# Router logits on the Scalar engine: one quad parked by a copy, both exponentials taken together

A Trainium2 kernel in raw Bass, reviewed for correctness before it was run.

## The reference

~~~python
import numpy as np
import jax
import jax.numpy as jnp
def _softmax(x, axis=-1):
    return jax.nn.softmax(x, axis=axis)
def _gelu(x):
    return jax.nn.gelu(x, approximate=True)
def _silu(x):
    return jax.nn.silu(x)
def _sigmoid(x):
    return jax.nn.sigmoid(x)
def _layernorm(x, axis=-1, eps=1e-05):
    m = jnp.mean(x, axis=axis, keepdims=True)
    v = jnp.var(x, axis=axis, keepdims=True)
    return (x - m) / jnp.sqrt(v + eps)
def _scatter_add(tgt, idx, src, axis=0):
    return tgt.at[idx].add(src)
def _segment_sum(src, seg, n):
    return jax.ops.segment_sum(src, seg, n)
kernel_name = 'mk_seq_postln_d1_jaxref_r8_e9314e'
def setup_inputs(seed: int=0):
    np.random.seed(seed)
    _w = jnp.asarray
    def _L0_attn_setup():
        import jax, jax.numpy as jnp
        import numpy as np
        CHUNK = 64
        HEADS = 16
        def _chunk_mask(T, cs):
            idx = jnp.arange(T)
            blk = idx // cs * cs
            qb = blk[:, None]
            kb = blk[None, :]
            masked = (qb >= kb) & (idx[None, :] - idx[:, None] - 2 * (kb - qb) >= 1)
            return masked
        key = jax.random.key(seed)
        ks = jax.random.split(key, 6)
        B, T, C = (2, 256, 128)
        w = 0.02
        return {'x': jax.random.normal(ks[0], (B, T, C), jnp.float32), 'Wq': jax.random.normal(ks[1], (C, C), jnp.float32) * w, 'bq': jnp.zeros((C,), jnp.float32), 'Wk': jax.random.normal(ks[2], (C, C), jnp.float32) * w, 'bk': jnp.zeros((C,), jnp.float32), 'Wv': jax.random.normal(ks[3], (C, C), jnp.float32) * w, 'bv': jnp.zeros((C,), jnp.float32), 'Wo': jax.random.normal(ks[4], (C, C), jnp.float32) * w, 'bo': jnp.zeros((C,), jnp.float32), 'attn_scale': jnp.full((1,), 1.0 / np.sqrt(C // HEADS), jnp.float32)}
    _L0_attn_in = _L0_attn_setup()
    def _L0_ffn_setup():
        import jax, jax.numpy as jnp
        import numpy as np
        H = 128
        I = 64
        E = 32
        TOP_K = 6
        N_GROUP = 8
        TOPK_GROUP = 4
        SCALE = 2.5
        N_SHARED = 2
        SI = I * N_SHARED
        B, S = (2, 128)
        key = jax.random.key(seed)
        ks = jax.random.split(key, 8)
        x = jax.random.normal(ks[0], (B, S, H), jnp.float32)
        gate_weight = jax.random.normal(ks[1], (E, H), jnp.float32) * 0.02
        e_score_correction_bias = jax.random.normal(ks[2], (E,), jnp.float32) * 0.01
        experts_gate_up = jax.random.normal(ks[3], (E, 2 * I, H), jnp.float32) * 0.02
        experts_down = jax.random.normal(ks[4], (E, H, I), jnp.float32) * 0.02
        shared_gate_w = jax.random.normal(ks[5], (SI, H), jnp.float32) * 0.02
        shared_up_w = jax.random.normal(ks[6], (SI, H), jnp.float32) * 0.02
        shared_down_w = jax.random.normal(ks[7], (H, SI), jnp.float32) * 0.02
        return {'x': x, 'gate_weight': gate_weight, 'e_score_correction_bias': e_score_correction_bias, 'experts_gate_up': experts_gate_up, 'experts_down': experts_down, 'shared_gate_w': shared_gate_w, 'shared_up_w': shared_up_w, 'shared_down_w': shared_down_w}
    _L0_ffn_in = _L0_ffn_setup()
    _d = {'L0_attn_x': _L0_attn_in['x'], 'L0_attn_Wq': _L0_attn_in['Wq'], 'L0_attn_bq': _L0_attn_in['bq'], 'L0_attn_Wk': _L0_attn_in['Wk'], 'L0_attn_bk': _L0_attn_in['bk'], 'L0_attn_Wv': _L0_attn_in['Wv'], 'L0_attn_bv': _L0_attn_in['bv'], 'L0_attn_Wo': _L0_attn_in['Wo'], 'L0_attn_bo': _L0_attn_in['bo'], 'L0_attn_attn_scale': _L0_attn_in['attn_scale'], 'L0_ffn_gate_weight': _L0_ffn_in['gate_weight'], 'L0_ffn_e_score_correction_bias': _L0_ffn_in['e_score_correction_bias'], 'L0_ffn_experts_gate_up': _L0_ffn_in['experts_gate_up'], 'L0_ffn_experts_down': _L0_ffn_in['experts_down'], 'L0_ffn_shared_gate_w': _L0_ffn_in['shared_gate_w'], 'L0_ffn_shared_up_w': _L0_ffn_in['shared_up_w'], 'L0_ffn_shared_down_w': _L0_ffn_in['shared_down_w']}
    _x0 = _d['L0_attn_x']
    _d['L0_attn_x'] = jax.random.normal(jax.random.fold_in(jax.random.key(seed), 1), (2, 1024, 128), dtype=_x0.dtype)
    del _x0
    return _d
def reference(L0_attn_x, L0_attn_Wq, L0_attn_bq, L0_attn_Wk, L0_attn_bk, L0_attn_Wv, L0_attn_bv, L0_attn_Wo, L0_attn_bo, L0_attn_attn_scale, L0_ffn_gate_weight, L0_ffn_e_score_correction_bias, L0_ffn_experts_gate_up, L0_ffn_experts_down, L0_ffn_shared_gate_w, L0_ffn_shared_up_w, L0_ffn_shared_down_w):
    def _L0_attn_ref(x, Wq, bq, Wk, bk, Wv, bv, Wo, bo, attn_scale):
        import jax, jax.numpy as jnp
        import numpy as np
        CHUNK = 64
        HEADS = 16
        def _chunk_mask(T, cs):
            idx = jnp.arange(T)
            blk = idx // cs * cs
            qb = blk[:, None]
            kb = blk[None, :]
            masked = (qb >= kb) & (idx[None, :] - idx[:, None] - 2 * (kb - qb) >= 1)
            return masked
        B, T, C = x.shape
        H = HEADS
        D = C // H
        q = (x @ Wq.T + bq).reshape(B, T, H, D)
        k = (x @ Wk.T + bk).reshape(B, T, H, D)
        v = (x @ Wv.T + bv).reshape(B, T, H, D)
        scores = jnp.einsum('bqhd,bkhd->bhqk', q, k) * attn_scale[0]
        mask = _chunk_mask(T, CHUNK)
        scores = jnp.where(mask[None, None], -jnp.inf, scores)
        attn = jax.nn.softmax(scores, axis=-1)
        out = jnp.einsum('bhqk,bkhd->bqhd', attn, v).reshape(B, T, C)
        return out @ Wo.T + bo
    def _L0_ffn_ref(x, gate_weight, e_score_correction_bias, experts_gate_up, experts_down, shared_gate_w, shared_up_w, shared_down_w):
        import jax, jax.numpy as jnp
        import numpy as np
        H = 128
        I = 64
        E = 32
        TOP_K = 6
        N_GROUP = 8
        TOPK_GROUP = 4
        SCALE = 2.5
        N_SHARED = 2
        SI = I * N_SHARED
        B, S = (2, 128)
        b, s, h = x.shape
        xf = x.reshape(-1, h)
        T = xf.shape[0]
        logits = xf.astype(jnp.float32) @ gate_weight.astype(jnp.float32).T
        scores = jax.nn.sigmoid(logits)
        sfc = scores + e_score_correction_bias[None, :]
        gs = E // N_GROUP
        group_scores = sfc.reshape(T, N_GROUP, gs).max(axis=-1)
        _, gidx = jax.lax.top_k(group_scores, TOPK_GROUP)
        gmask = jnp.zeros((T, N_GROUP), bool).at[jnp.arange(T)[:, None], gidx].set(True)
        smask = jnp.repeat(gmask, gs, axis=1)
        masked = jnp.where(smask, sfc, 0.0)
        _, topk_idx = jax.lax.top_k(masked, TOP_K)
        tw = jnp.take_along_axis(scores, topk_idx, axis=1)
        tw = tw / (tw.sum(-1, keepdims=True) + 1e-20)
        tw = (tw * SCALE).astype(xf.dtype)
        combine = jnp.zeros((T, E), xf.dtype).at[jnp.arange(T)[:, None], topk_idx].add(tw)
        def expert_step(acc, inp):
            gu, dn, c = inp
            g = xf @ gu[:I].T
            u = xf @ gu[I:].T
            o = jax.nn.silu(g) * u @ dn.T
            return (acc + c[:, None] * o, None)
        routed, _ = jax.lax.scan(expert_step, jnp.zeros_like(xf), (experts_gate_up, experts_down, combine.T))
        sh = jax.nn.silu(xf @ shared_gate_w.T) * (xf @ shared_up_w.T)
        shared_out = sh @ shared_down_w.T
        return (routed + shared_out).reshape(b, s, h)
    x = L0_attn_x
    x = _layernorm(x + _L0_attn_ref(x, L0_attn_Wq, L0_attn_bq, L0_attn_Wk, L0_attn_bk, L0_attn_Wv, L0_attn_bv, L0_attn_Wo, L0_attn_bo, L0_attn_attn_scale), axis=-1)
    x = _layernorm(x + _L0_ffn_ref(x, L0_ffn_gate_weight, L0_ffn_e_score_correction_bias, L0_ffn_experts_gate_up, L0_ffn_experts_down, L0_ffn_shared_gate_w, L0_ffn_shared_up_w, L0_ffn_shared_down_w), axis=-1)
    return x
_drawn_inputs = setup_inputs
def setup_inputs(seed=0):
    import zlib
    import numpy as np
    out = dict(_drawn_inputs(seed))
    spreads = {'L0_attn_bq': (0.0, 0.8),
     'L0_attn_bk': (0.0, 0.8),
     'L0_attn_bv': (0.0, 0.384),
     'L0_attn_bo': (0.0, 0.1)}
    factors = {'L0_attn_Wq': 8.0,
     'L0_attn_Wk': 8.0,
     'L0_attn_Wv': 8.0,
     'L0_ffn_gate_weight': 8.0,
     'L0_ffn_e_score_correction_bias': 8.0,
     'L0_ffn_experts_gate_up': 8.0,
     'L0_ffn_experts_down': 8.0,
     'L0_ffn_shared_gate_w': 8.0,
     'L0_ffn_shared_up_w': 8.0,
     'L0_ffn_shared_down_w': 8.0}
    for name, (base, spread) in spreads.items():
        noise = np.random.default_rng([zlib.crc32(name.encode()), seed]).standard_normal(out[name].shape)
        drawn = base * np.exp(spread * noise) if base else spread * noise
        out[name] = jnp.asarray(drawn.astype(out[name].dtype))
    for name, factor in factors.items():
        out[name] = (out[name] * factor).astype(out[name].dtype)
    return out
~~~

## The kernel before

This version passed the check below.

Parts that the change does not touch are left out, as marked.

~~~python
import concourse.bass as bass
from concourse import mybir
from concourse.alu_op_type import AluOpType as ALU
from contextlib import ExitStack
P = 128
B, T, C = 2, 1024, 128
HEADS, D = 16, 8
CHUNK = 64
E, I, TOP_K = 32, 64, 6
N_GROUP, TOPK_GROUP = 8, 4
ROUTE_SCALE = 2.5
EPS = 1e-5
BANK = 512
NTOK = B * T
NT = NTOK // P
NC = NTOK // BANK
KT = T // P
HG = 4
GPB = HEADS // HG
NG = B * GPB
STRIP = P // HG
NS = 3
NPAIR = E // 2
WIDE_G = N_GROUP + 8 - TOPK_GROUP
WIDE_E = E + 8 - TOP_K
NU = NPAIR + 1
ROWS_QK = 48
MROW = 96
K_MAX = 72
K_EXP = MROW + 3
ONES = float.fromhex("0x1.007f000000000p+0")
def max_units():
    units = []
    for qt in range(KT - 1, -1, -1):
        n = T - P * qt
        for part, (k0, m) in enumerate([(P * qt, min(n, BANK)), (P * qt + BANK, n - BANK)]):
            if m <= 0:
                continue
            per = BANK // m if BANK % m == 0 else 1
            for j in range(0, HG, per):
                units.append(([(j + a, qt, k0, m, a * m) for a in range(per)], m, part))
    return units
def exp_units():
    units = []
    for kt in range(KT - 1, -1, -1):
# ... lines 46 to 48 left out
        elif 2 * n > BANK:
            per, stride = 2, BANK
        else:
            per, stride = 4, n
        units += [(kt, j, per, stride) for j in range(0, HG, per)]
    return units
MAXU, EXPU = max_units(), exp_units()
NM = len(MAXU) + 1
NE = len(EXPU)
EXPS_UP_TO = {kt: sum(u[0] >= kt for u in EXPU) for kt in range(KT)}
PIECE = 256
PIECES = [(kt, c0) for kt in range(KT - 1, -1, -1) for c0 in range(0, P * (kt + 1), PIECE)]
NV = len(PIECES)
PIECES_UP_TO = {kt: sum(p[0] >= kt for p in PIECES) for kt in range(KT)}
UPPER_DONE = PIECES_UP_TO[KT // 2]
HALF = KT // 2
PLACE = {kt: ((KT - 1 - kt) % 2, 0) if kt >= HALF else ((HALF - 1 - kt) // 2, (HALF - 1 - kt) % 2 * BANK)
         for kt in range(KT)}
PLACE_FROM = {kt: (0, kt + 2) if kt >= HALF else (0, HALF + 1 - PLACE[kt][0]) for kt in range(KT - 2)}
PLACE_FROM.update({KT - 1: (-1, HALF - 2), KT - 2: (-1, 0)})
QUAD = 4
TAIL = ([("out", 0, t) for t in range(QUAD)] + [("turn", 0, 0), ("proj", 0, 0)]
        + [("out", 1, t) for t in range(QUAD)] + [("turn", 1, 0), ("x1T", 0, 0), ("proj", 1, 0), ("logit", 0, 0),
                                                  ("x1T", 1, 0), ("logit", 1, 0), ("comb", 0, 0), ("comb", 1, 0)])
COMB = TAIL.index(("comb", 0, 0))
TAIL_AT = dict(zip([*range(1, 15), 19, 21, 31, 32], range(len(TAIL))))
NORM_AT = (8, 15)
ROUTER_AT, ROUTER_SLICES = 22, 8
LAST = -3e38
def attention_order():
    ev, mm, vv = ([(g, n) for g in range(NG) for n in range(k)] for k in (NE, NM, NV))
    hop, rows_latency, load = 240, 4500, 6000
    LEAD = 1.5
# ... lines 82 to 86 left out
    i = {"e": 0, "m": 0, "v": 0, "t": 0}
    lag = {"out": 800, "turn": 900, "proj": 1100, "x1T": 1500, "logit": 700, "comb": 0}
    streams = {"e": ev, "m": mm, "v": vv, "t": tt}
    def run_act(until):
# ... lines 91 to 100 left out
    def ready_e():
        k = i["e"]
        g, n = ev[k]
        kt = EXPU[n][0]
        out = max(m_done.get((g, NM - 1), 1e18) + rows_latency, x_done.get(ev[k - 2], 1e18) if k >= 2 else 0)
        pg, pk = PLACE_FROM[kt]
        if g + pg >= 0:
# ... lines 108 to 110 left out
    def ready_m():
        k = i["m"]
        g, n = mm[k]
        if k / NM - i["e"] / NE > LEAD and i["e"] < len(ev):
            return 1e18
        out = m_done.get(mm[k - 2], 1e18) if k >= 2 else 0
        if n == NM - 1:
            out = max(out, m_done[g, n - 1] + 2 * hop)
# ... lines 119 to 121 left out
    def ready_v():
        g, n = vv[i["v"]]
        kt, c0 = PIECES[n]
        out = x_done.get((g, EXPS_UP_TO[kt] - 1), 1e18) + (1200 if n + 1 == PIECES_UP_TO[kt] else 0)
        if kt == KT - 1:
            out = max(out, copied.get((g - 1, c0 // BANK), 1e18))
        return out
    def ready_t():
        return tail_ready if i["m"] == len(mm) else 1e18
    while any(i[k] < len(s) for k, s in streams.items()):
        run_act(t)
# ... lines 133 to 135 left out
        if not now and act_todo and min(c[0] for c in ready) > min(max(a[3], act) for a in act_todo):
            run_act(min(max(a[3], act) for a in act_todo))
            continue
        when, _, k = min(now, key=lambda c: c[1]) if now else min(ready)
        t = max(t, when)
        if k == "e":
# ... lines 142 to 146 left out
        elif k == "m":
            g, n = mm[i[k]]
            if n < NM - 1:
                cells, m, part = MAXU[n]
                t += len(cells) * (m + P * (part == 0)) / 2.4
                dve = max(dve, t + hop) + len(cells) * m / 0.96 + 70
            else:
                t += P / 2.4
                dve = max(dve, t + hop) + 1000
            m_done[g, n] = dve
            tail_ready = dve
        elif k == "t":
            kind, q, _ = TAIL[i[k]]
            if kind == "x1T":
                masks_before.append(sum(x_done.get((g, EXPS_UP_TO[kt] - 1), 1e18) <= t - 1500
                                        for g in range(NG) for kt in range(KT)))
            t += {"proj": 900, "logit": 400, "comb": 250}.get(kind, 250)
            tail_ready = t + lag[kind]
            if kind == "proj":
                x1_ready = t + 3500
            if TAIL[i[k] + 1][0] == "x1T":
                tail_ready = max(tail_ready, x1_ready)
            if kind in ("turn", "x1T", "logit", "comb"):
                act_todo.append(("t", 0, i[k], t + hop, 500))
        else:
            g, n = vv[i[k]]
            kt, c0 = PIECES[n]
# ... lines 174 to 183 left out
def build(nc, a, out):
    f32, bf16, f32r = mybir.dt.float32, mybir.dt.bfloat16, mybir.dt.float32r
    u32 = mybir.dt.uint32
    ACT, AX = mybir.ActivationFunctionType, mybir.AxisListType
    ctx = ExitStack()
    with ctx:
        def sb(name, shape, dt):
            return ctx.enter_context(nc.sbuf_tensor(name, shape, dt))
        def sem(name):
            return ctx.enter_context(nc.semaphore(name))
# ... lines 194 to 197 left out
        bq, bk, bqs = (sb(n, [P, 1], f32) for n in ("bq", "bk", "bqs"))
        scale = sb("scale", [P, 1], f32)
        ones = sb("ones", [1, P], f32)
        bob, ebias = sb("bob", [P, C], f32), sb("ebias", [P, E], f32)
# ... lines 202 to 218 left out
        with ExitStack() as early:
            def first(name, shape, dt):
                return early.enter_context(nc.sbuf_tensor(name, shape, dt))
            xT, V = first("xT", [P, NTOK], f32), first("V", [P, NT, C], f32)
            wq, wk, wv, bvr = (first(n, [P, C], f32) for n in ("wq", "wk", "wv", "bvr"))
            first("filler", [P, 4 * C], f32)
            probs = first("probs", [P, 2, HG * T], f32)
        x1hi, x1lo = (sb(n, [P, NTOK], f32r) for n in ("x1hi", "x1lo"))
        att, attT = (sb(n, [P, QUAD * C], f32) for n in ("att", "attT"))
# ... lines 228 to 236 left out
        def piece_of(n):
            at[0] += n
            return work[:, at[0] - n:at[0]]
        sc, sfc, comb, ex = (piece_of(KT * E) for _ in range(4))
        comb3 = comb.rearrange("p (t e) -> p t e", e=E)
        gs, g_rest = (piece_of(KT * WIDE_G).rearrange("p (t g) -> p t g", g=WIDE_G) for _ in range(2))
# ... lines 243 to 245 left out
        combT = rows_q[0:E, NS - 1, :].bitcast(f32)
        comb_rows = rows_k[:, NS - 1, :].bitcast(f32).rearrange("p (s t) -> p s t", t=BANK)
        CB = HG * T // 2 // BANK
        ps = ctx.enter_context(nc.psum_tensor("ps", [P, 8 * BANK], f32))
        def bank(n, cols=BANK, at=0):
            return ps[:, n * BANK + at:n * BANK + at + cols]
        wq_loaded = sem("wq_loaded")
        proj_loaded = sem("proj_loaded")
        xT_loaded = [sem(f"xT_loaded_{n}") for n in range(NC)]
        ones_set = sem("ones_set")
        attn_consts_loaded = sem("attn_consts_loaded")
        tail_consts_loaded = sem("tail_consts_loaded")
        comb_stored = [sem(f"comb_stored_{n}") for n in range(NC)]
        comb_rows_loaded = [sem(f"comb_rows_loaded_{n}") for n in range(CB)]
        unit_loaded = [sem("unit_loaded_0"), sem("unit_loaded_1")]
        bq_scaled = sem("bq_scaled")
        proj_done = sem("proj_done")
        proj_copied = sem("proj_copied")
        split_steps = sem("split_steps")
        parts_ready = sem("parts_ready")
        parts_stored = [sem("parts_stored_0"), sem("parts_stored_1")]
        v_projected = sem("v_projected")
        v_ready = sem("v_ready")
        slot0_cleared = sem("slot0_cleared")
        slots_cleared = sem("slots_cleared")
        rows_loaded = [sem(f"rows_loaded_{n}") for n in range(NS)]
        max_rows_loaded = [sem(f"max_rows_loaded_{n}") for n in range(NS)]
        max_scores = sem("max_scores")
        max_read = sem("max_read")
        max_joined = sem("max_joined")
        max_split_steps = sem("max_split_steps")
        max_split = sem("max_split")
        exp_scores = sem("exp_scores")
        exps_ready = sem("exps_ready")
        values_ready = sem("values_ready")
        values_used = sem("values_used")
        output_copied = [sem("output_copied_0"), sem("output_copied_1")]
        unit_split_steps = sem("unit_split_steps")
        out_by_token = sem("out_by_token")
        sums_inverted = sem("sums_inverted")
        out_by_channel = sem("out_by_channel")
        projected = sem("projected")
        x_biased = sem("x_biased")
        consts_set = sem("consts_set")
        stats_ready = sem("stats_ready")
        moments_ready = sem("moments_ready")
        var_ready = sem("var_ready")
        rstd_ready = sem("rstd_ready")
        x1_normed = sem("x1_normed")
        x1_by_channel = sem("x1_by_channel")
        x1_high = sem("x1_high")
        gate_split = sem("gate_split")
        logits_ready = sem("logits_ready")
        router_steps = sem("router_steps")
        comb_ready = sem("comb_ready")
        comb_by_expert = sem("comb_by_expert")
        gates_ready, ups_ready = sem("gates_ready"), sem("ups_ready")
        silu_ready = sem("silu_ready")
        gated_ready = sem("gated_ready")
        hidden_ready = sem("hidden_ready")
        hidden_high = sem("hidden_high")
        hidden_low = sem("hidden_low")
        down_done = sem("down_done")
        sum_copied = sem("sum_copied")
        sum_by_token = sem("sum_by_token")
        y_summed = sem("y_summed")
        y_ready = sem("y_ready")
        squares_masked = sem("squares_masked")
        out_stored = [sem("out_stored_0"), sem("out_stored_1")]
        tail_read = [sem("tail_read_6"), sem("tail_read_7")]
        scr = a["scratch"]
        def pairs(i):
            return i - (i + NU - 1) // NU
        def wait_read(eng, i):
            if i % NU:
                eng.wait_ge(gated_ready, pairs(i + 1))
            else:
                eng.wait_ge(hidden_ready, i + 1)
        TOP = 6 + NM % 2
        FIRST_BANKS = (6, 7, 0, 1)
        def max_bank(g, n):
            return FIRST_BANKS[n % len(FIRST_BANKS)] if g == 0 else 6 + n % 2
        ACC, BACK = 6, 7
        BACK_AT = {34: 0, 39: 1, 55: 2}
        SUM_AT = {at + 2: n for at, n in BACK_AT.items()}
        STORE_AT = {at + 9: n for at, n in SUM_AT.items() if n < NC - 2}
        ROOT_AT = {NORM_AT[0] + 1: (2, 2 * QUAD), NORM_AT[1] + 1: (3, 3 * QUAD),
                   **{at + 2: (4 + n, QUAD * n) for at, n in SUM_AT.items()}, NC * NU: (7, 3 * QUAD)}
        def tail_bank(b, k):
            which = k % 2 if b == 0 else 1
            return tail_read[which], bank(6 + which)
        def tail_count(b, k):
            return k // 2 + 1 if b == 0 else len(TAIL) // 2 + k + 1
        def wait_step(eng, b, k):
            eng.wait_ge(tail_bank(b, k)[0], tail_count(b, k))
        pe_order, act_order, masks_before, _ = attention_order()
        block = ctx.enter_context(nc.Block())
        @block.sync
        def _(sp):
            def load_chunk(n):
                sp.dma_start(xT[:, n * BANK:(n + 1) * BANK],
                             a["xT"][:, n * BANK:(n + 1) * BANK]).then_inc(xT_loaded[n], 16)
            load_chunk(0)
            sp.dma_start(wq[:, :], a["wqT"]).then_inc(wq_loaded, 16)
            sp.dma_start(bq[:, :], a["bq"]).then_inc(proj_loaded, 16)
            sp.dma_start(scale[:, :], a["attn_scale"].to_broadcast([P, 1])).then_inc(proj_loaded, 16)
            sp.dma_start(wk[:, :], a["wkT"]).then_inc(proj_loaded, 16)
            sp.dma_start(bk[:, :], a["bk"]).then_inc(proj_loaded, 16)
# ... lines 354 to 360 left out
            def load_rows(g):
# ... lines 362 to 365 left out
                for which, dst, reps in ((0, rows_q, None), (1, rows_k, 3)):
                    part = scr[which, b, :, r, :].rearrange("h (d j) t -> h d (j t)", d=D)
                    if reps is None:
                        spans = ((0, 24, part), (24, 16, part[0:2]), (40, 8, part[0]))
                    else:
                        spans = ((0, 24, part[0:1].to_broadcast([3, D, HG * T])),
                                 (24, 16, part[1:2].to_broadcast([2, D, HG * T])), (40, 8, part[2]))
                    for at, n, src in spans:
                        sp.dma_start(dst[at:at + n, s, :], src).then_inc(rows_loaded[s], 16)
            for n in range(2 * NC):
                q_or_k, n4 = n % 2, n // 2
# ... lines 377 to 434 left out
        def _(pool):
# ... lines 436 to 446 left out
            def values(g):
# ... lines 448 to 450 left out
                c0 = (g % GPB) * STRIP
                src = V[:, (g // GPB) * KT:(g // GPB + 1) * KT, c0:c0 + STRIP]
                pool.tensor_copy(Vg[:, g % 2, :, :, 0:D],
                                 src.rearrange("p k (j d) -> p k j d", d=D)).then_inc(values_ready, 1)
                pool.wait_ge(values_ready, g + 1)
            def mask(g, kt):
# ... lines 457 to 506 left out
                    root(n, at_, QUAD)
                low_part(i)
            root(*ROOT_AT[NC * NU], QUAD)
        @block.scalar
        def _(act):
            act.wait_ge(proj_loaded, 64)
            act.activation(bqs[:, :], bq[:, :], ACT.Copy, scale=scale[:, 0:1]).then_inc(bq_scaled, 1)
            act.wait_ge(bq_scaled, 1)
            for n in range(2 * NC):
                act.wait_ge(proj_done, n + 1)
                if n >= 2:
                    act.wait_ge(parts_ready, n - 1)
                how = dict(scale=scale[:, 0:1], bias=bqs[:, 0:1]) if n % 2 == 0 else dict(bias=bk[:, 0:1])
                act.activation(q32[:, n % 2, :], bank(n % 2), ACT.Identity, **how).then_inc(proj_copied, 1)
                act.activation(parts[:, n, 0, :], bank(n % 2), ACT.Identity, **how).then_inc(proj_copied, 1)
            for n in range(NC):
                act.wait_ge(v_projected, n + 1)
                act.copy(V[:, 4 * n:4 * n + 4, :], bank(2 + n).rearrange("p (t c) -> p t c", c=C)).then_inc(v_ready, 1)
            def exponentials(g, n):
                kt, j, per, stride = EXPU[n]
                cols = P * (kt + 1)
                act.wait_ge(exp_scores, NE * g + n + 1)
                pg, pk = PLACE_FROM[kt]
                if g + pg >= 0:
                    act.wait_ge(values_used, NV * (g + pg) + PIECES_UP_TO[pk])
                slot, c = PLACE[kt]
                src = ps[:, (n % 2) * 2 * BANK:(n % 2 + 1) * 2 * BANK]
                if per > 1:
                    src = src[:, 0:per * stride].rearrange("p (j n) -> p j n", j=per)[:, :, 0:cols]
                    dst = probs[:, slot, :].rearrange("p (j n) -> p j n", j=HG)[:, j:j + per, c:c + cols]
                else:
                    src = src[:, 0:cols]
                    dst = probs[:, slot, j * T + c:j * T + c + cols]
                act.activation(dst, src, ACT.Exp).then_inc(exps_ready, 1)
            def copy_output(g, h):
                act.wait_ge(values_used, NV * g + (UPPER_DONE if h else NV))
                act.copy(oT[:, g, h * BANK:(h + 1) * BANK], bank(4 + h)).then_inc(output_copied[h], 1)
            def tail_step(b, k):
                kind, q, _ = TAIL[k]
                n, (o, src) = 2 * b + q, tail_bank(b, k)
                if kind == "turn":
                    act.wait_ge(out_by_channel, n + 1)
                    act.copy(attT[:, :], src).then_inc(o, 1)
                elif kind == "x1T":
                    act.wait_ge(x1_by_channel, n + 1)
                    if n == 0:
                        act.wait_ge(values_ready, NG)
                    act.copy(x1hi[:, n * BANK:(n + 1) * BANK], src).then_inc(x1_high, 1)
                elif kind == "logit":
                    act.wait_ge(logits_ready, n + 1)
                    if n == 2:
                        act.wait_ge(comb_ready, 1)
                    act.activation(ex[:, q * QUAD * E:(q + 1) * QUAD * E], src[:, 0:QUAD * E], ACT.Exp,
                                   scale=-1.0).then_inc(o, 1)
                elif kind == "comb":
                    act.wait_ge(comb_by_expert, n + 1)
                    cols = slice(n * BANK, (n + 1) * BANK)
                    act.copy(combT[:, cols], src[0:E, :]).then_inc(o, 1)
                    act.wait_ge(o, tail_count(b, k))
                    act.dma_start(a["weights"][:, cols], combT[:, cols]).then_inc(comb_stored[n], 16)
            for kind, g, n in act_order:
                if kind == "x":
                    exponentials(g, n)
                elif kind == "c":
                    copy_output(g, n)
                else:
                    tail_step(g, n)
            def expert_sum(n):
                act.wait_ge(down_done, NU * (n + 1))
                if n >= 2:
                    act.wait_ge(sum_by_token, n - 1)
                act.copy(moT[:, n % 2, :], bank(ACC)).then_inc(sum_copied, 1)
            def high_part(i):
                act.wait_ge(hidden_ready, i + 1)
                if i >= 2:
                    act.wait_ge(down_done, i - 1)
                act.copy(hhi[:, i % 2, :], hh[:, i % 2, :]).then_inc(hidden_high, 1)
            for i in range(NC * NU + 1):
                if i >= NU and i % NU == 2:
                    expert_sum(i // NU - 1)
                if i - 1 in TAIL_AT:
                    tail_step(1, TAIL_AT[i - 1])
                if i < NC * NU:
                    act.wait_ge(gates_ready, i + 1)
                    if i >= 2:
                        wait_read(act, i - 2)
                    act.activation(sg[:, i % 2, :], bank(i % 2), ACT.Silu).then_inc(silu_ready, 1)
                if COMB + i < len(TAIL):
                    tail_step(0, COMB + i)
                if i >= 1:
                    high_part(i - 1)
            expert_sum(NC - 1)
        @block.vector
        def _(dve):
            dve.memset(ones[:, :], 1.0).then_inc(ones_set, 1)
            dve.memset(rows_q[0:MROW, 0, :].bitcast(f32), 0.0).then_inc(slot0_cleared, 1)
            dve.memset(rows_k[0:MROW, 0, :].bitcast(f32), 0.0).then_inc(slot0_cleared, 1)
            dve.memset(rows_k[MROW:P, 0, :].bitcast(f32), ONES).then_inc(slot0_cleared, 1)
            for n in range(2 * NC):
                s = n % 2
                dve.wait_ge(proj_copied, 2 * n + 2)
                dve.tensor_tensor(r32[:, s, :], q32[:, s, :], parts[:, n, 0, :], ALU.subtract).then_inc(split_steps, 1)
                dve.wait_ge(split_steps, 2 * n + 1)
                dve.tensor_copy(parts[:, n, 1, :], r32[:, s, :]).then_inc(split_steps, 1)
                dve.wait_ge(split_steps, 2 * n + 2)
                dve.tensor_tensor(parts[:, n, 2, :], r32[:, s, :], parts[:, n, 1, :],
                                  ALU.subtract).then_inc(parts_ready, 1)
            def maxima(g):
                for n, (cells, m, part) in enumerate(MAXU):
                    j, qt = cells[0][:2]
                    per = len(cells)
                    dve.wait_ge(max_scores, NM * g + n + 1)
                    src = bank(max_bank(g, n), per * m).rearrange("p (j m) -> p j m", j=per)
                    dve.tensor_reduce(mx[:, part, j:j + per, qt], src, AX.X, ALU.max).then_inc(max_read, 1)
                wide = KT - BANK // P
                dve.wait_ge(max_read, (NM - 1) * (g + 1))
# ... lines 623 to 641 left out
            dve.tensor_tensor(gate_lo[:, :], gate_w[:, :], gate_hi[:, :], ALU.subtract).then_inc(gate_split, 1)
            dve.wait_ge(x_biased, 1)
            steps = [0]
            def steps_before(n):
                steps[0] += n
                return steps[0] - n
            def output(b, k):
                _, q, i = TAIL[k]
                t, (done, src) = KT * b + QUAD * q + i, tail_bank(b, k)
                o = src.rearrange("p (h e) -> p h e", e=STRIP)
                dve.wait_ge(out_by_token, t + 1)
                dve.reciprocal(rec[:, t % 2, :], o[:, :, D]).then_inc(sums_inverted, 1)
                dve.wait_ge(sums_inverted, t + 1)
                if i == 0 and t:
                    dve.wait_ge(out_by_channel, 2 * b + q)
                if t == 0:
                    dve.wait_ge(v_ready, NC)
                dve.tensor_tensor(att[:, i * C:(i + 1) * C].rearrange("p (h d) -> p h d", d=D), o[:, :, 0:D],
                                  rec[:, t % 2, :].unsqueeze(2).to_broadcast([P, HEADS, D]),
                                  ALU.mult).then_inc(done, 1)
            def residual(b, k):
                n, (done, src) = 2 * b + TAIL[k][1], tail_bank(b, k)
                dve.wait_ge(projected, n + 1)
                quad = x[:, QUAD * n:QUAD * (n + 1), :]
                dve.tensor_tensor(quad, src.rearrange("p (t c) -> p t c", c=C), quad, ALU.add).then_inc(done, 1)
            def statistics(b, k):
                n, (done, _) = 2 * b + TAIL[k][1], tail_bank(b, k)
                dve.wait_ge(done, tail_count(b, k))
                for t in range(QUAD * n, QUAD * (n + 1)):
                    dve.bn_stats(stats[:, t, :], x[:, t, :]).then_inc(stats_ready, 1)
            def aggregate(n, before):
                dve.wait_ge(stats_ready, before + QUAD)
                for t in range(QUAD * n, QUAD * (n + 1)):
                    dve.bn_aggr(mv[:, t, :], stats[:, t, :]).then_inc(moments_ready, 1)
                dve.wait_ge(moments_ready, before + QUAD)
                quad = slice(QUAD * n, QUAD * (n + 1))
                dve.tensor_scalar(ve[:, quad], mv[:, quad, 1], EPS, None, ALU.add).then_inc(var_ready, 1)
            def first_norm(n, before):
                dve.wait_ge(rstd_ready, before + 1)
                for t in range(QUAD * n, QUAD * (n + 1)):
                    dve.tensor_scalar(x[:, t, :], x[:, t, :], mv[:, t, 0:1], rstd[:, t:t + 1],
                                      ALU.subtract, ALU.mult).then_inc(x1_normed, 1)
            def x1_low(b, k):
                n, (done, src) = 2 * b + TAIL[k][1], tail_bank(b, k)
                dve.wait_ge(x1_high, n + 1)
                cols = slice(n * BANK, (n + 1) * BANK)
                dve.tensor_tensor(x1lo[:, cols], src, x1hi[:, cols], ALU.subtract).then_inc(done, 1)
            sc3, sfc3 = (v.rearrange("p (t e) -> p t e", e=E) for v in (sc, sfc))
            per = E // N_GROUP
            by_token = [P, KT, E]
            def router(b, n):
                if n == 0:
                    for q in range(2):
                        k = TAIL.index(("logit", q, 0))
                        dve.wait_ge(tail_bank(b, k)[0], tail_count(b, k))
                    if b == 0:
                        dve.memset(gs[:, :, N_GROUP:], LAST).then_inc(router_steps, 1)
                        dve.memset(msk[:, :, E:], LAST).then_inc(router_steps, 1)
                        dve.wait_ge(router_steps, steps_before(2) + 2)
                    dve.tensor_scalar(ex, ex, 1.0, None, ALU.add).then_inc(router_steps, 1)
                    dve.wait_ge(router_steps, steps_before(1) + 1)
                    dve.reciprocal(sc, ex).then_inc(router_steps, 1)
                    steps_before(1)
                elif n == 1:
                    dve.wait_ge(router_steps, steps_before(1))
                    dve.tensor_tensor(sfc3, sc3, ebias[:, :].unsqueeze(1).to_broadcast(by_token),
                                      ALU.add).then_inc(router_steps, 1)
                    dve.wait_ge(router_steps, steps_before(1))
                    dve.tensor_reduce(gs[:, :, 0:N_GROUP], sfc.rearrange("p (t g e) -> p t g e", e=per, g=N_GROUP),
                                      AX.X, ALU.max).then_inc(router_steps, 1)
                elif n == 2:
                    dve.wait_ge(router_steps, steps_before(KT))
                    for t in range(KT):
                        dve.max(g8[:, t, :], gs[:, t, 0:N_GROUP]).then_inc(router_steps, 1)
                elif n == 3:
                    dve.wait_ge(router_steps, steps_before(1))
                    dve.memset(g8[:, :, TOPK_GROUP:], LAST).then_inc(router_steps, 1)
                    dve.wait_ge(router_steps, steps_before(KT))
                    for t in range(KT):
                        dve.match_replace(g_rest[:, t, :], g8[:, t, :], gs[:, t, :], LAST).then_inc(router_steps, 1)
                    dve.wait_ge(router_steps, steps_before(1))
                    dve.tensor_tensor(keep, gs[:, :, 0:N_GROUP], g_rest[:, :, 0:N_GROUP],
                                      ALU.not_equal).then_inc(router_steps, 1)
                    dve.wait_ge(router_steps, steps_before(1))
                    dve.tensor_tensor(msk[:, :, 0:E].rearrange("p t (g e) -> p t g e", e=per),
                                      sfc.rearrange("p (t g e) -> p t g e", e=per, g=N_GROUP),
                                      keep.unsqueeze(3).to_broadcast([P, KT, N_GROUP, per]),
                                      ALU.mult).then_inc(router_steps, 1)
                elif n == 4:
                    dve.wait_ge(router_steps, steps_before(KT))
                    for t in range(KT):
                        dve.max(m8[:, t, :], msk[:, t, 0:E]).then_inc(router_steps, 1)
                elif n == 5:
                    dve.wait_ge(router_steps, steps_before(1))
                    dve.memset(m8[:, :, TOP_K:], LAST).then_inc(router_steps, 1)
                    dve.wait_ge(router_steps, steps_before(KT))
                    for t in range(KT):
                        dve.match_replace(rest[:, t, :], m8[:, t, :], msk[:, t, :], LAST).then_inc(router_steps, 1)
                elif n == 6:
                    dve.wait_ge(router_steps, steps_before(1))
                    if b:
                        dve.wait_ge(comb_by_expert, 2)
                    dve.tensor_tensor(comb3, msk[:, :, 0:E], rest[:, :, 0:E], ALU.not_equal).then_inc(router_steps, 1)
                    dve.wait_ge(router_steps, steps_before(1))
                    dve.tensor_tensor(comb, comb, sc, ALU.mult).then_inc(router_steps, 1)
                elif n == 7:
                    dve.wait_ge(router_steps, steps_before(1))
# ... lines 749 to 757 left out
            def tail(b, at):
                k = TAIL_AT.get(at - 1)
                if k is not None and TAIL[k][0] == "out":
                    output(b, k)
                elif k is not None and TAIL[k][0] == "proj":
                    residual(b, k)
                elif k is not None and TAIL[k][0] == "x1T":
                    x1_low(b, k)
                for q, first_at in enumerate(NORM_AT):
                    p = TAIL.index(("proj", q, 0))
                    n = 2 * b + q
                    if at == first_at:
# ... lines 770 to 784 left out
            def second_norm(n, step):
# ... lines 786 to 791 left out
                elif step == 2:
                    aggregate(n, QUAD * (4 + n))
                else:
                    dve.wait_ge(rstd_ready, (4 + n) + 1)
                    for t in range(QUAD * n, QUAD * (n + 1)):
# ... lines 797 to 799 left out
            for i in range(NC * NU):
# ... lines 801 to 810 left out
                if u:
# ... lines 812 to 816 left out
                    dve.tensor_tensor(hh[:, i % 2, :], comb_rows[:, p % CB, :], au[:, i % 2, :],
                                      ALU.mult).then_inc(hidden_ready, 1)
                else:
                    dve.tensor_tensor(hh[:, i % 2, :], bank(2 + i % 2), sg[:, i % 2, :],
                                      ALU.mult).then_inc(hidden_ready, 1)
# ... lines 822 to 824 left out
        def _(pe):
# ... lines 826 to 845 left out
            def max_unit(g, n):
# ... lines 847 to 849 left out
                if g == 0 and n == 2:
                    pe.wait_ge(proj_copied, 4 * NC)
                turn = len(FIRST_BANKS) if g == 0 else 2
                if n >= turn and n < NM - 1:
                    pe.wait_ge(max_read, (NM - 1) * g + n + 1 - turn)
# ... lines 855 to 863 left out
                cells, _, part = MAXU[n]
                for j, qt, k0, m, at in cells:
                    q = rows_q[0:K_MAX, s, j * T + qt * P:j * T + (qt + 1) * P]
                    mm = pe.matmul(bank(max_bank(g, n), m, at), q, rows_k[0:K_MAX, s, j * T + k0:j * T + k0 + m],
                                   start=True, stop=part == 1)
                    if part == 0:
# ... lines 870 to 910 left out
            def tail_step(b, k):
                kind, q, i = TAIL[k]
                n, (done, dst) = 2 * b + q, tail_bank(b, k)
                if b == 0 and k < 2:
                    pe.wait_ge(*((max_read, (NM - 1) * NG) if k == 0 else (max_split_steps, 3 * NG - 1)))
                else:
                    pe.wait_ge(done, tail_count(b, k) - 1)
                if kind == "out":
                    if q == 0 and i == 0:
# ... lines 920 to 926 left out
                elif kind == "turn":
                    last = TAIL.index(("out", q, QUAD - 1))
                    wait_step(pe, b, last)
                    wait_step(pe, b, last - 1)
# ... lines 931 to 933 left out
                elif kind == "proj":
                    wait_step(pe, b, TAIL.index(("turn", q, 0)))
                    for t in range(QUAD):
                        mm = pe.matmul(dst[:, t * P:(t + 1) * P], attT[:, t * P:(t + 1) * P], wo[:, :],
                                       start=True, stop=True)
                    mm.then_inc(projected, 1)
                elif kind == "x1T":
# ... lines 941 to 943 left out
                    mm.then_inc(x1_by_channel, 1)
                elif kind == "logit":
                    wait_step(pe, b, TAIL.index(("x1T", q, 0)))
                    pe.wait_ge(gate_split, 2)
                    for t in range(QUAD):
# ... lines 949 to 953 left out
                    mm.then_inc(logits_ready, 1)
                else:
                    pe.wait_ge(comb_ready, b + 1)
                    for t in range(QUAD):
# ... lines 958 to 971 left out
            for kind, g, n in pe_order:
# ... lines 973 to 976 left out
                elif kind == "v":
# ... lines 978 to 983 left out
                    values(g, n)
                else:
                    tail_step(g, n)
            def down(i):
# ... lines 988 to 996 left out
            def back(n):
                pe.wait_ge(sum_copied, n + 1)
                if n == 0:
                    wait_step(pe, 1, TAIL.index(("comb", 1, 0)))
                else:
                    pe.wait_ge(y_summed, n)
                for t in range(QUAD):
                    mm = pe.transpose(bank(BACK, P, t * P), moT[:, n % 2, t * P:(t + 1) * P], ident[:, :])
                mm.then_inc(sum_by_token, 1)
            for k in range(COMB, len(TAIL)):
                tail_step(0, k)
            for h in range(2):
# ... lines 1009 to 1019 left out
def kernel(**inputs):
# ... lines 1021 to 1051 left out
    for name, array in arrays.items():
        array = np.ascontiguousarray(array)
        feeds[f"in_{name}"] = array
        a[name] = nc.dram_tensor(f"in_{name}", array.shape, mb.dt.from_np(array.dtype), kind="ExternalInput").ap()
    a["scratch"] = nc.dram_tensor("scratch", (2, B, 3, C, T), mb.dt.bfloat16).ap()
    a["weights"] = nc.dram_tensor("weights", (E, NTOK), mb.dt.float32).ap()
    out = nc.dram_tensor("out", (NTOK, C), mb.dt.float32, kind="ExternalOutput").ap()
# ... lines 1059 to 1062 left out
~~~

## The change

The router needs exp(-logit) for two quads of tokens per batch. In batch 1 the two logit steps fall among the Silu activations of the expert loop, so each Exp costs its own change of activation table. The first quad's logits are now only copied from PSUM into `ex`, which still frees the bank at once. When the second quad arrives, its Exp and an in-place Exp of the parked quad run back to back, and a new semaphore `first_exps` tells the Vector engine that the first half is ready.

~~~diff
--- before.py
+++ after.py
@@ -294,8 +294,9 @@
         x1_normed = sem("x1_normed")
         x1_by_channel = sem("x1_by_channel")
         x1_high = sem("x1_high")
         gate_split = sem("gate_split")
+        first_exps = sem("first_exps")
         logits_ready = sem("logits_ready")
         router_steps = sem("router_steps")
         comb_ready = sem("comb_ready")
         comb_by_expert = sem("comb_by_expert")
@@ -555,10 +556,16 @@
                 elif kind == "logit":
                     act.wait_ge(logits_ready, n + 1)
                     if n == 2:
                         act.wait_ge(comb_ready, 1)
-                    act.activation(ex[:, q * QUAD * E:(q + 1) * QUAD * E], src[:, 0:QUAD * E], ACT.Exp,
-                                   scale=-1.0).then_inc(o, 1)
+                    first, second = ex[:, 0:QUAD * E], ex[:, QUAD * E:]
+                    if q == 0:
+                        act.copy(first, src[:, 0:QUAD * E]).then_inc(o, 1)
+                    else:
+                        act.activation(second, src[:, 0:QUAD * E], ACT.Exp, scale=-1.0).then_inc(o, 1)
+                        k0 = TAIL.index(("logit", 0, 0))
+                        act.wait_ge(tail_bank(b, k0)[0], tail_count(b, k0))
+                        act.activation(first, first, ACT.Exp, scale=-1.0).then_inc(first_exps, 1)
                 elif kind == "comb":
                     act.wait_ge(comb_by_expert, n + 1)
                     cols = slice(n * BANK, (n + 1) * BANK)
                     act.copy(combT[:, cols], src[0:E, :]).then_inc(o, 1)
@@ -690,11 +697,11 @@
             per = E // N_GROUP
             by_token = [P, KT, E]
             def router(b, n):
                 if n == 0:
-                    for q in range(2):
-                        k = TAIL.index(("logit", q, 0))
-                        dve.wait_ge(tail_bank(b, k)[0], tail_count(b, k))
+                    k = TAIL.index(("logit", 1, 0))
+                    dve.wait_ge(tail_bank(b, k)[0], tail_count(b, k))
+                    dve.wait_ge(first_exps, b + 1)
                     if b == 0:
                         dve.memset(gs[:, :, N_GROUP:], LAST).then_inc(router_steps, 1)
                         dve.memset(msk[:, :, E:], LAST).then_inc(router_steps, 1)
                         dve.wait_ge(router_steps, steps_before(2) + 2)
~~~

## The check

The check is the build for the chip, then a run in the instruction-level simulator with its race detector on. The run must end, and the outputs must be finite and agree with the reference within bounds. The ways it can end:

A. it passes
B. a data race: two accesses to the same memory (SBUF, PSUM or DRAM) that nothing orders, a PSUM bank conflict among them
C. a semaphore race: a wait that different increments can meet, or an increment or clear that is not ordered with a wait and can change what the wait sees
D. deadlock or hang: instructions wait on each other for ever, whether the build finds the cycle, the simulator stops, or the run times out
E. NaN or inf turns up in an output or on the way
F. wrong values: finite, but they differ from the reference by more than the check allows
G. a read of memory that was never written or still holds another tile's data, or an access out of bounds
H. the build refuses the kernel: no space, an operand or instruction that the hardware rules do not allow, or a check of the builder such as low-precision accumulation
I. the chip stops the program with an error

## The review, before the run

**Numbering.** In `TAIL`, x1T 0 is 11, proj 1 is 12, logit 0 is 13, x1T 1 is 14, logit 1 is 15, comb 0 is 16 and comb 1 is 17.
- For b=0, `tail_bank` gives `k % 2`, so both logit steps use `tail_read_7` and bank 7, with counts 13//2+1 = 7 and 8.
- For b=1 everything is on `tail_read_7` with count 10+k, so the logits are 23 and 25.

**Copy to in-place Exp (ACT to ACT read after write).** This is the place that deserves the least trust, because engine order alone does not make it safe.
- The code waits `act.wait_ge(tail_bank(b, k0)[0], tail_count(b, k0))`, which is 7 or 23, exactly the increment that the copy makes through `.then_inc(o, 1)`.
- No other increment can stand in for it. PE waits `done` at `tail_count(b, k) - 1` before each later step on that bank, so increments on `tail_read_7` are serial.
- By then ACT has itself issued increment 8 or 25, so the wait may see the higher value. That value presupposes the copy's increment.
- Waiting for a count already passed is an existing pattern: `wait_step(pe, b, last)` followed by `last - 1` does it for b=1.

**Exp to Vector.**
- The second half is covered by the wait on logit 1 (8 or 25), the increment of the `second` activation.
- The first half is covered by `dve.wait_ge(first_exps, b + 1)`. There is one increment per batch from one engine: 1, then 2.
- The dropped wait on logit 0 was on the same semaphore with a lower count, so nothing is lost. The copy's write also precedes `first_exps` through ACT's own wait.

**Reuse of `ex` across batches.**
- The batch 1 copy is behind `if n == 2: act.wait_ge(comb_ready, 1)`, which is still ahead of both branches.
- `comb_ready` follows batch 0's router, which waited on `first_exps`. The old in-place Exp, the Vector engine's in-place add and the new copy are therefore ordered.
- Step n=3 follows in ACT program order.

**Memory under `ex`.** Whatever `work` overlays, the old code also wrote the first half at logit 0 and needed it intact until the router. The new late write falls inside that same period of ownership.

**PSUM.** Bank 7 is read by the copy instead of the Exp and is released by the same increment. The late Exp touches only SBUF, so there is no new bank conflict and no stale read of the bank.

**Deadlock.**
- The new ACT wait is already met when reached: PE issues logit 1 only after 7 (b=0) or 24 (b=1), and ACT waited on `logits_ready` for that step.
- `first_exps` follows the second Exp in the same step, with no dependence on another engine between them.
- For b=1, `TAIL_AT` puts k=13 at 14 and k=15 at 21, so ACT runs them at i=15 and i=22. Both Exps precede that trip's gate wait and Silu.
- `act_order` is not edited.

**Shapes and dtypes.** `ex` has KT*E = 256 columns, so `ex[:, 0:128]` and `ex[:, 128:]` match `src[:, 0:128]`. Input and output of the in-place activation are the same access pattern. `act.copy` from PSUM is used elsewhere in the kernel.

**Uninitialised reads.** q=0 always precedes q=1, because PE cannot issue logit 1 before logit 0 has been read.

**Numerics.** The copy keeps the logits in the buffer that already held their exponentials, and the same Exp with `scale=-1.0` follows. The result should be unchanged.

**Resources.** About 84 semaphores are allocated against the 256 on the core, of which some are reserved.

**Benefit.** The skill's page "ScalarE: Activation LUTs" says that copy is filler in every table set and that changing sets costs about 2.7 µs. The rearrangement is thus sensible and adds no table dependence.

Chances: A 95%, B 1.5%, C 1%, D 1%, E 0.3%, F 0.5%, G 0.3%, H 0.3%, I 0.1%.

Forecast: A

## The result

The version passed the check.

## Which parts matter

Each of these was run through the same check:

- the change without its part at lines 559 to 560 (from `act.activation(ex[:, q * QUAD * E:(q + 1) * QUAD * E], src[:, 0:QUAD *`) of the kernel before: deadlocked ("DeadlockException: Deadlock detected! / simulate(): machine quiescent with 28 timeline(s) still parked — deadlock: /   core 0 I-1703: parked on SemWait { wait: SyncWait { sync_type: semaphore, id: 166, ant_name: Some("comb_by_expert"), wait_mode: sem_ge_imm, wait_value: Some(1), wait_reg: None }, receive_overhead_ns: 8 }")
- the change without its part at lines 694 to 696 (from `for q in range(2):`) of the kernel before: failed with a data race ("RaceCondition: Single-core race (core 0) / READ(oT) without proper synchronization with prior op WRITE(oT) which is Activation instruction #212, but this READ is only synchronized with Activation instructions through #211. / Prior Instruction I-1679 : ACT Activation wait:S[tail_read_7]>=7 out=[dt.float32@oT_set+768:[[8192, 128], [1, 128]]] in=[dt.float32@oT_set+768:[[8192, 128], [1, 128]], 0, -1, 0] func=ActivationFunctionType.Exp  update:S[first_exps]++1")

## Why

**What the change relies on.** In each batch the first quad's half of `ex` is now written twice by the Scalar engine: by the copy in logit step q=0, then by the in-place Exp in step q=1. The Vector engine must wait for the second write.

**Vector read after the late Exp.** `dve.wait_ge(first_exps, b + 1)` orders it, against the one increment per batch in `act.activation(first, first, ACT.Exp, scale=-1.0).then_inc(first_exps, 1)`. A run decides this place. With the old Vector waits kept and the new Scalar code in, the detector stopped with "READ(oT) without proper synchronization with prior op WRITE(oT)". The write it names is the `Exp` with `update:S[first_exps]++1`. The old waits count `tail_read_7` only, and those increments come from the copy and from the Exp of `second`. The late Exp follows both in Scalar program order, so neither of the counts in those waits covers it.

**The buffer.** The same text shows that `ex` lies inside `oT`. The write starts at `oT_set+768` and takes 128 columns of an 8192-wide row. Three pieces of KT*E = 256 columns (`sc`, `sfc`, `comb`) come before `ex`, which gives 768.

**The increment has to exist.** With the old Scalar activation kept and the new Vector waits in, the run deadlocked.
- In code order, the Scalar engine's logit steps of batch 0 come first. In that variant they raise only `tail_read_7`.
- The Vector engine's `router(0, 0)` then waits for `first_exps` to reach 1, which nothing raises.
- The router's later slices come after that wait. PE's comb step needs `pe.wait_ge(comb_ready, b + 1)`.
- The Scalar engine's comb step stands last, at `act.wait_ge(comb_by_expert, n + 1)` with n=0. That fits the printed parked wait on `comb_by_expert` with value 1.

So Scalar waits for PE, PE for Vector, and Vector for an increment that was left out. The text prints one of 28 parked timelines, and the increments of `comb_ready` and `comb_by_expert` stand in lines left out. The middle of the chain is therefore read from the waits.

**Copy to in-place Exp.** Both are Scalar instructions on the same bytes. The new code waits on the copy's own increment, `act.wait_ge(tail_bank(b, k0)[0], tail_count(b, k0))`. For batch 0 that is 13 // 2 + 1 = 7, and the tool text shows exactly `wait:S[tail_read_7]>=7` on that Exp. For batch 1 it is 23, by the same functions. PE waits for `tail_count(b, k) - 1` before each later step on the bank, so a higher count already implies the copy's increment. Leaving out this wait: not run.

**Second batch.** `act.wait_ge(comb_ready, 1)` stands before both branches, so the parking copy of batch 1 still waits for batch 0's router. Moving it into only one branch: not run.

**Values.** The Exp sees the same logits and the same `scale=-1.0`, through an intermediate copy into an `f32` half that formerly held the results. The check found the outputs within bounds.

**Not settled.** No run shown gives a time, so the saving in table changes is not shown.

## On a chip

A pass in the simulator shows order and values under its own model, but gives no measure of the table loads on a chip. The Trainium skill's page on the activation tables puts a change of set at about 2.7 µs and has copy in every set, so a saving is plausible, but nothing shown measures it.

## The review in hindsight

The forecast was right. The step that decided it was taking the two halves of `ex` apart: the second half goes with the logit 1 count on `tail_read_7`, the first only with `first_exps`, "one increment per batch from one engine: 1, then 2". The runs with a part left out confirm both sides: without the Vector wait there is a race, and without the increment a deadlock.

Its numbers hold too. It worked out 7 for the Scalar engine's own wait in batch 0, and the tool text prints `tail_read_7]>=7`. The remark "Whatever `work` overlays" left the buffer open, and the race text names it as `oT`.

The place it trusted least, the copy followed by the in-place Exp, is one that neither partial run tests by itself: one keeps it whole, and the other takes out the copy, the wait and the late Exp together. Its argument there rests on the wait for the copy's own increment and on the serial counts in PE's `pe.wait_ge(done, tail_count(b, k) - 1)`, both of which are printed; the pass agrees with it.

## What to carry to other kernels

When an operation is split so that a later instruction finishes a buffer, the consumer must be ordered after that later instruction; the old semaphore may now count only the earlier steps. Here the old waits gave a race on the late write, and the new wait without its increment gave a deadlock, so the two edits have to go in together. When a deadlock report names one parked wait, follow the waits back: the printed semaphore can lie several engines away from the missing increment.
